# A change to a kernel

A Trainium2 kernel in raw Bass. Each change is traced through the code before it is run; then its result is given, and at the end why.

## The inputs

The reference program's inputs, by name, type and shape:

~~~text
x: float32 [16, 256, 512]
ctx_2048: float32 [16, 256, 512]
g_xattn: float32 [1]
g_ffn: float32 [1]
L0_xattn_ssm_kernel: float32 [32, 512]
L0_xattn_D: float32 [32]
L0_ffn_gate_up_packed: int32 [2816, 64]
L0_ffn_gate_up_scales: float16 [4, 2816]
L0_ffn_down_packed: int32 [512, 176]
L0_ffn_down_scales: float16 [11, 512]
~~~

## The kernel

This version passes the check below. Parts that the changes do not touch are left out, as marked.

~~~python
from contextlib import ExitStack
import concourse.bass as bass
from concourse import mybir
F32 = mybir.dt.float32
F16 = mybir.dt.float16
I32 = mybir.dt.int32
ALU = mybir.AluOpType
ACT = mybir.ActivationFunctionType
AX_X = mybir.AxisListType.X
AX_XY = mybir.AxisListType.XY
RMAX = bass.bass_isa.ReduceOp.max
P = 128
BATCH, CHANNELS, L = 16, 256, 512
HD = 8
HEADS = CHANNELS // HD
LB = L // P
QUAD = 4
ROWS = QUAD * P
INNER = 1408
IC = INNER // P
GU = 2 * IC
HALF = HD * 8
EXT = HALF + 32
PAIRS = 4 * HALF + 32
SLOTS_Z = 5
LN_EPS = 1e-5
RMS_EPS = 1e-6
TB = 2
DB = IC // 2 + 1
SIZES = [2, 2] + [QUAD] * ((HEADS - QUAD) // QUAD)
GROUPS = len(SIZES)
FIRST_HEAD = [sum(SIZES[:g]) for g in range(GROUPS + 1)]
GROUP_OF = [g for g in range(GROUPS) for _ in range(SIZES[g])]
X1_SLOTS = 9
BANKS = 3
TILE_TICKS = 4
STEP_TICKS = 3
TILES = GROUPS * GU
GROUP_TICKS = GU * TILE_TICKS
STEPS = {TILE_TICKS * at + 1 + STEP_TICKS * k: (at // GU, at % GU, k) for at in range(TILES) for k in range(LB)}
SCALED = {}
for _tick in sorted(STEPS):
    if STEPS[_tick][2] < LB - 1:
        SCALED[STEPS[_tick]] = len(SCALED) + 1
TICKS = {}
def place(tick, stage, *what):
    TICKS.setdefault(int(tick), []).append((stage,) + what)
for _at in range(GROUPS * IC):
    _tick = TILE_TICKS * (2 * _at + 1) + 1 + STEP_TICKS * (LB - 1)
    place(_tick, "make_h", _at // IC, _at % IC)
    place(_tick + 1, "h_high", _at // IC, _at % IC)
    place(_tick + 2, "h_low", _at // IC, _at % IC)
HEAD_TICKS = GROUP_TICKS // QUAD
WINDOWS = [None, None, 0, 34] + [GROUP_TICKS * (2 + n // QUAD) - 10 - (QUAD - n % QUAD) * HEAD_TICKS
                                 for n in range(HEADS - QUAD)]
WINDOWS.append(WINDOWS[-1] + HEAD_TICKS)
WINDOW = [(0, "add_attention", -1), (0, "load_taps", 1), (0, "conv", 0, 0, 0), (1, "weigh", 0, 0), (3, "sum", 0, 0), (2, "scale_c", 1),
          (3, "norm_scalars", -1), (4, "normalise", -1), (4, "conv", 0, 1, 0), (5, "conv", 0, 1, 1), (6, "weigh", 0, 1), (7, "sum", 0, 1),
          (6, "turn_c", 1), (1, "load_c", 2), (7, "take_c", 1), (7, "turn_x", -1), (8, "pairs", 1, 0), (8, "x_high", -1),
          (8, "conv", 0, 2, 0), (9, "conv", 0, 2, 1), (9, "x_low", -1), (10, "conv", 0, 2, 2), (10, "pairs", 1, 1),
          (11, "weigh", 0, 2), (12, "sum", 0, 2), (11, "high", 1, 0), (11, "make_q", 1), (12, "low", 1, 0), (13, "high", 1, 1),
          (2, "load_x", 2), (14, "conv", 0, 3, 0), (15, "turn_q", 1), (15, "conv", 0, 3, 1), (16, "take_q", 1),
          (15, "stats", 2), (15, "low", 1, 1), (16, "conv", 0, 3, 2), (17, "conv", 0, 3, 3), (18, "weigh", 0, 3), (19, "sum", 0, 3),
          (18, "scalars", 2), (21, "turn_out", 0)]
for _n in range(2, HEADS + 1):
    _wide = WINDOWS[_n + 1] - WINDOWS[_n] if _n < HEADS else HEAD_TICKS
    for _at, _stage, _shift, *_rest in WINDOW:
        _own = _n + _shift
        if _own < HEADS and (_shift >= 0 or _n > 2):
            place(WINDOWS[_n] + _at * _wide // HEAD_TICKS, _stage, _own, *_rest)
DOWN_CHUNKS = [0, 1, 2, 3, 5, 6, 7, 7, 10, 11, 11]
SQUARE_AT, MEAN_AT, FINISH_AT = 12, 13, 16
def place_down(tick, head, chunks, square, mean, finish):
    for c in range(IC):
        place(tick + chunks[c], "down", head, c)
    place(tick + square, "square_y", head)
    place(tick + mean, "y_scalars", head)
    place(tick + finish, "finish", head)
for _n in range(HEADS - QUAD):
    _g = GROUP_OF[_n]
    _i = _n - FIRST_HEAD[_g] + (0 if _g > 1 else 2 - _g)
    place_down(GROUP_TICKS * (_g + 1) + 8 + HEAD_TICKS * _i, _n, DOWN_CHUNKS, SQUARE_AT, MEAN_AT, FINISH_AT)
for _i in range(QUAD):
    place_down(GROUP_TICKS * GROUPS + 8 + IC * _i, HEADS - QUAD + _i, range(IC), IC, IC + 1, IC + 2)
LAST_TICK = max(TICKS) + 1
GATE_BATCHES = [(0, 2), (2, 2), (4, 2), (6, 2), (8, 2), (10, 1)]
DOWN_BATCHES = [(0, 2), (2, 2), (4, 2)]
MAX_COLS = 2 * 2 * P
GATE_AT = {4: 3, 13: 4, 22: 5}
DOWN_AT = {60: 0, 84: 1, 110: 2}
for _tick, _batch in GATE_AT.items():
    place(_tick, "unpack_gate", _batch)
for _tick, _batch in DOWN_AT.items():
    place(_tick, "unpack_down", _batch)
place(28, "split_scales")
place(32, "store_scales")
place(40, "spread_scales")
DOWN_STEPS = 2 * len(DOWN_BATCHES) + 4
def gate_words(batch):
    first, count = GATE_BATCHES[batch]
    return LB * first * 2 * P // 4, LB * count * 2 * P // 4
def columns(g):
    first = FIRST_HEAD[g] % QUAD
    return slice(first * P, (first + SIZES[g]) * P)
def wait(eng, sem, count):
    if not isinstance(count, int) or count > 0:
        eng.wait_ge(sem, count)
def flamingo_block(nc, x, ctx, g_xattn, g_ffn, taps, skip, gu_packed, gu_scales, dn_packed, dn_scales,
                   identity, out):
    with ExitStack() as es:
        def sb(name, shape, dt):
            return es.enter_context(nc.sbuf_tensor(name, shape, dt))
        def ps(name, shape, dt=F32):
            return es.enter_context(nc.psum_tensor(name, shape, dt))
        def sem(name):
            return es.enter_context(nc.semaphore(name))
        toeplitz = nc.dram_tensor("toeplitz_taps", [HEADS, 2, P + L], F16, kind="Internal").ap()
        tap_scale = nc.dram_tensor("tap_scale", [HEADS + QUAD, 1], F32, kind="Internal").ap()
        dn_rows = nc.dram_tensor("dn_rows", [2, IC, L], F16, kind="Internal").ap()
        w_gu = sb("w_gu", [P, LB, 2 * INNER], F16)
        w_dn = sb("w_dn", [P, 2, IC, L], F16)
        ident = sb("ident", [P, P], F32)
        x_in = sb("x_in", [P, 4, L], F32)
        c_in = sb("c_in", [P, 2, L], F32)
# ... lines 125 to 132 left out
        o_cols = sb("o_cols", [P, 2, LB, P], F32)
# ... lines 134 to 156 left out
        GW = LB * 2 * INNER // 4
        DW = DB * L // 4
        VW = LB * MAX_COLS // 4
        DN = TB * L // 4
# ... lines 161 to 174 left out
        def h_at(g, part, c, rows):
            if g < 2:
                return (first_h, second_h)[g][:, part, c, rows]
            if g % 2 == 0:
                return h_even[:, part, c, rows]
            return (odd_high, odd_low)[part][:, c, rows]
# ... lines 181 to 183 left out
        def col(n):
            return const[:, n:n + 1]
        sums = ps("gate_up", [P, BANKS, ROWS])
        y_sum = ps("y_sum", [P, L])
        conv_banks = [ps("conv", [P, 2, 512]), sums[:, 0:2]]
        def conv_home(head, n):
            return conv_banks[n % 2 if head < 2 else 0]
        def tile_bank(g, tile):
            return sums[:, (g * GU + tile) % BANKS, columns(g)]
        def y_home(head):
            spared = head - (HEADS - QUAD)
            return sums[:, spared - 1, :] if spared > 0 else y_sum[:, :]
        turn_a = ps("turn_a", [P, 512])
        turn_b = ps("turn_b", [P, 512])
        small_in, k_loaded, dn_loaded, scales_in = sem("small_in"), sem("k_loaded"), sem("dn_loaded"), sem("scales_in")
        gu_loaded = [sem(f"gu_loaded{n}") for n in range(2)]
        peaks_turned, peaks_wide = sem("peaks_turned"), sem("peaks_wide")
        x_loaded = [sem(f"x_loaded{n}") for n in range(4)]
        c_loaded = [sem(f"c_loaded{n}") for n in range(2)]
        t_loaded = [sem(f"t_loaded{n}") for n in range(2)]
        factor_loaded = sem("factor_loaded")
        taps_stored, factors_stored, ident_in = sem("taps_stored"), sem("factors_stored"), sem("ident_in")
        stored = [sem(f"stored{n}") for n in range(X1_SLOTS)]
        z_zeroed = sem("z_zeroed")
        zeroed, k_step, w_small, tanh_done = sem("zeroed"), sem("k_step"), sem("w_small"), sem("tanh_done")
        bits_done, w_scaled, scales_split, rows_stored = (
            sem("bits_done"), sem("w_scaled"), sem("scales_split"), sem("rows_stored"))
        step_ready, step_done, step_scaled = sem("step_ready"), sem("step_done"), sem("step_scaled")
        dn_spread = sem("dn_spread")
        c_peak, x_moments, c_clamped, x_aggr, c_pow, var_ready, c_recip = (
            sem("c_peak"), sem("x_moments"), sem("c_clamped"), sem("x_aggr"), sem("c_pow"), sem("var_ready"),
            sem("c_recip"))
        rs_ready, q_scale, q_affine, row_factor = sem("rs_ready"), sem("q_scale"), sem("q_affine"), sem("row_factor")
        c_rows_ready, q_rows_ready, c_turned, q_turned = (
            sem("c_rows_ready"), sem("q_rows_ready"), sem("c_turned"), sem("q_turned"))
        c_cols_ready, q_cols_ready, pairs_ready, pairs_hi, pairs_lo = (
            sem("c_cols_ready"), sem("q_cols_ready"), sem("pairs_ready"), sem("pairs_hi"), sem("pairs_lo"))
        conv_done, z_filled, o_ready = sem("conv_done"), sem("z_filled"), sem("o_ready")
        out_turned, x1_ready, x1_moments, x1_aggr, var2_ready, rs2_ready, xn_affine = (
            sem("out_turned"), sem("x1_ready"), sem("x1_moments"), sem("x1_aggr"), sem("var2_ready"),
            sem("rs2_ready"), sem("xn_affine"))
        xn_rows_ready, xn_turned, xn_hi, xn_lo = (
            sem("xn_rows_ready"), sem("xn_turned"), sem("xn_hi"), sem("xn_lo"))
        gate_done, up_done, silu_done, h_ready, h_hi, h_lo = (
            sem("gate_done"), sem("up_done"), sem("silu_done"), sem("h_ready"), sem("h_hi"), sem("h_lo"))
        y_done, squared, mean_square, y_rs, y_scale, out_ready = (
            sem("y_done"), sem("squared"), sem("mean_square"), sem("y_rs"), sem("y_scale"), sem("out_ready"))
        def small(head, c, n=1):
            return head_small[:, head % 4, c:c + n]
        def spread(ap, step, count):
            a = [list(pair) for pair in ap.ap]
            return bass.AP(tensor=ap.tensor, offset=ap.offset, ap=[a[0], a[1], [step, count], a[2]])
        block = es.enter_context(nc.Block())
        def rows_of(tensor, head, half):
            return tensor[8 * half:8 * half + 8, head * HD:head * HD + HD, :].rearrange("b i l -> i b l")
        def load_x(eng, head):
            wait(eng, x1_ready, head - 3)
            for half in range(2):
                eng.dma_start(x_in[64 * half:64 * half + 64, head % 4, :],
                              rows_of(x, head, half)).then_inc(x_loaded[head % 4], 16)
        @block.sync
        def _(sp):
            def load_c(head):
                wait(sp, c_turned, head - 1)
                for half in range(2):
                    sp.dma_start(c_in[64 * half:64 * half + 64, head % 2, :],
                                 rows_of(ctx, head, half)).then_inc(c_loaded[head % 2], 16)
            def load_taps(head):
                wait(sp, conv_done, (head - 1) * LB)
                first = toeplitz[head:head + 1, 0, 1:1 + L]
                windows = bass.AP(tensor=first.tensor, offset=first.offset, ap=[[1, P], [P + L, 2], [1, L]])
                sp.dma_start(t_in[:, head % 2, :, :], windows).then_inc(t_loaded[head % 2], 16)
            def load_factors():
                first = tap_scale[0:HEADS, 0:1]
                everywhere = bass.AP(tensor=first.tensor, offset=first.offset, ap=[[0, P], [1, HEADS]])
                sp.dma_start(tap_factor[:, :], everywhere).then_inc(factor_loaded, 16)
            def store(head):
                sp.wait_ge(out_ready, head + 1)
                for half in range(2):
                    sp.dma_start(rows_of(out, head, half),
                                 x1[64 * half:64 * half + 64, head % X1_SLOTS, :]).then_inc(stored[head % X1_SLOTS], 16)
            def store_scales():
                sp.wait_ge(scales_split, 5)
                sp.dma_start(dn_rows.rearrange("a g o -> a (g o)").rearrange("a (p c) -> p a c", p=P),
                             scale16[:, :, :]).then_inc(rows_stored, 16)
            def spread_scales():
                sp.wait_ge(rows_stored, 16)
                for part in range(2):
# ... lines 272 to 316 left out
            for n in range(X1_SLOTS):
                sp.wait_ge(stored[n], 32 * len(range(n, HEADS, X1_SLOTS)))
        @block.tensor
        def _(pe):
            turned = {"c": 0, "q": 0, "out": 0, "x": 0}
            def turn(bank, src, done):
                for b in range(LB):
                    mm = pe.transpose(bank[:, P * b:P * b + P], src[:, b], ident[:, :])
                mm.then_inc(done, 1)
            def turn_c(head):
                wait(pe, c_cols_ready, turned["c"] * 2)
                wait(pe, x1_ready, turned["out"])
                pe.wait_ge(c_rows_ready, head + 1)
                turn(turn_a, c_in[:, head % 2, :].rearrange("p (b t) -> p b t", b=LB), c_turned)
                turned["c"] += 1
            def turn_q(head):
                wait(pe, q_cols_ready, turned["q"] * 2)
                wait(pe, xn_lo, turned["x"])
                pe.wait_ge(q_rows_ready, head + 1)
                turn(turn_b, q_rows[:, :].rearrange("p (b t) -> p b t", b=LB), q_turned)
                turned["q"] += 1
            def turn_out(head):
                wait(pe, c_cols_ready, turned["c"] * 2)
                wait(pe, x1_ready, turned["out"])
                pe.wait_ge(o_ready, (head + 1) * LB)
                turn(turn_a, o_cols[:, head % 2], out_turned)
                turned["out"] += 1
            def turn_x(head):
                wait(pe, q_cols_ready, turned["q"] * 2)
                wait(pe, xn_lo, turned["x"])
                pe.wait_ge(xn_rows_ready, head + 1)
                turn(turn_b, xn_rows[:, :].rearrange("p (b t) -> p b t", b=LB), xn_turned)
                turned["x"] += 1
            def conv(head, n, b):
                if b == 0:
                    wait(pe, z_filled, (head * LB + n - (head < 2)) * 3)
                    if n == 0:
                        pe.wait_ge(t_loaded[head % 2], (head // 2 + 1) * 16)
                    if n % 2 == 0:
                        pe.wait_ge(pairs_lo, head * 2 + n // 2 + 1)
                for part, moving in ((0, (pair_hi, pair_lo)), (1, (pair_hi,))):
                    w = t_in[:, head % 2, part, (n - b) * P:(n - b + 1) * P]
                    for m in moving:
                        for half in range(2):
                            mm = pe.matmul(conv_home(head, n)[:, half, 0:PAIRS], w, m[:, head % 2, 2 * b + half, :],
                                           start=(b == 0 and part == 0 and m is pair_hi),
                                           stop=(b == n and part == 1))
                if b == n:
                    mm.then_inc(conv_done, 1)
            def gate_up_step(g, tile, k):
                at = g * GU + tile
                if k > 0:
                    pe.wait_ge(step_scaled, SCALED[g, tile, k - 1])
                else:
                    if tile == 0:
                        pe.wait_ge(xn_lo, FIRST_HEAD[g + 1])
                    if g == 0 and tile % 2 == 0:
                        pe.wait_ge(w_scaled, 1 + [first <= tile // 2 < first + count
                                                  for first, count in GATE_BATCHES].index(True))
                    if at >= BANKS:
                        pe.wait_ge(h_ready if (at - BANKS) % 2 else silu_done, (at - BANKS) // 2 + 1)
                bank = tile_bank(g, tile)
                w = w_gu[:, k, tile * P:(tile + 1) * P]
                pe.matmul(bank, w, xn_cols[:, g % 2, 0, k, columns(g)], start=(k == 0), stop=False,
                          skip_group_check=(k > 0))
                mm = pe.matmul(bank, w, xn_cols[:, g % 2, 1, k, columns(g)], start=False, stop=True,
                               skip_group_check=(k > 0))
                if k < LB - 1:
                    mm.then_inc(step_done, 1)
                elif tile % 2:
                    mm.then_inc(up_done, 1)
                else:
                    mm.then_inc(gate_done, 1)
            def down(head, c):
                g = GROUP_OF[head]
                s = head - FIRST_HEAD[g]
                if c == 0:
                    if head == 0:
                        pe.wait_ge(w_scaled, len(GATE_BATCHES) + DOWN_STEPS)
                    if head <= HEADS - QUAD:
                        wait(pe, out_ready, head)
                    elif head == HEADS - QUAD + 1:
                        pe.wait_ge(silu_done, GROUPS * IC)
                        pe.wait_ge(h_ready, GROUPS * IC)
                if s == 0:
                    pe.wait_ge(h_lo, g * IC + c + 1)
                bank = y_home(head)
                rows = slice(s * P, s * P + P)
                pe.matmul(bank, h_at(g, 0, c, rows), w_dn[:, 0, c, :], start=(c == 0), stop=False)
                pe.matmul(bank, h_at(g, 0, c, rows), w_dn[:, 1, c, :], start=False, stop=False)
                mm = pe.matmul(bank, h_at(g, 1, c, rows), w_dn[:, 0, c, :], start=False, stop=(c == IC - 1))
                if c == IC - 1:
                    mm.then_inc(y_done, 1)
            pe.wait_ge(ident_in, 16)
            turn_c(0)
            turn_q(0)
            turn_c(1)
            for n in range(3):
                for b in range(n + 1):
                    conv(0, n, b)
            turn_q(1)
            for b in range(LB):
                conv(0, 3, b)
            pe.wait_ge(q_cols_ready, 4)
            pe.wait_ge(w_small, 2)
            pe.transpose(turn_b[0:32, 0:P], peaks_at[:, :], ident[:, :]).then_inc(peaks_turned, 1)
            turn_out(0)
            conv(1, 0, 0)
            pe.wait_ge(peaks_wide, 2)
            pe.transpose(turn_b[:, P:P + 32], peaks_row[:, 0:P], ident[0:32, 0:32]).then_inc(peaks_turned, 1)
            conv(1, 1, 0)
            conv(1, 1, 1)
            pe.wait_ge(w_small, 3)
            turn_x(0)
            for b in range(3):
                conv(1, 2, b)
            turn_c(2)
            for b in range(LB):
                conv(1, 3, b)
            turn_q(2)
            turn_out(1)
            turn_x(1)
            for tick in range(LAST_TICK):
                step = STEPS.get(tick)
                if step:
                    gate_up_step(*step)
                for stage, *what in TICKS.get(tick, []):
                    if stage == "conv":
                        conv(*what)
                    elif stage == "turn_c":
                        turn_c(*what)
                    elif stage == "turn_q":
                        turn_q(*what)
                    elif stage == "turn_out":
                        turn_out(*what)
                    elif stage == "turn_x":
                        turn_x(*what)
                    elif stage == "down":
                        down(*what)
        @block.scalar
        def _(act):
            def scale_c(head):
                act.wait_ge(c_recip, head + 1)
                act.activation(c_in[:, head % 2, :], c_in[:, head % 2, :], ACT.Copy,
                               scale=small(head, CREC)).then_inc(c_rows_ready, 1)
            def make_q(head):
                wait(act, q_turned, head)
                act.wait_ge(q_affine, head + 1)
                act.activation(q_rows[:, :], x_in[:, head % 4, :], ACT.Identity, scale=small(head, QS),
                               bias=small(head, QB)).then_inc(q_rows_ready, 1)
            def extend(dst, bank, done, scale):
                src = bank[:, :].rearrange("p (g c) -> p g c", c=HALF)
                act.activation(dst[:, :, 0:HALF], src, ACT.Copy, scale=scale).then_inc(done, 1)
                act.activation(dst[:, :, HALF:EXT], src[:, :, 0:EXT - HALF], ACT.Copy, scale=scale).then_inc(done, 1)
            def take_c(head):
                wait(act, pairs_ready, head * 4)
                act.wait_ge(c_turned, head + 1)
                extend(c_cols, turn_a, c_cols_ready, 32.0)
            def take_q(head):
                wait(act, z_filled, (head - 1) * LB * 3)
                act.wait_ge(q_turned, head + 1)
                extend(q_cols[:, head % 2], turn_b, q_cols_ready, 1.0)
            def pairs_high(head, n):
                if n == 0:
                    wait(act, conv_done, (head - 1) * LB)
                act.wait_ge(pairs_ready, head * 4 + 2 * n + 2)
                act.activation(pair_hi[:, head % 2, 4 * n:4 * n + 4, :], pair32[:, 4 * n:4 * n + 4, :],
                               ACT.Copy).then_inc(pairs_hi, 1)
            def normalise(head):
                wait(act, xn_turned, head)
                act.wait_ge(xn_affine, head + 1)
                act.activation(xn_rows[:, :].rearrange("p (t k m) -> p t k m", t=LB, k=2),
                               x1[:, head % X1_SLOTS, :].rearrange("p (t m k) -> p t k m", t=LB, k=2),
                               ACT.Identity, scale=small(head, RS2),
                               bias=small(head, QB2)).then_inc(xn_rows_ready, 1)
            def x_high(head):
                act.wait_ge(xn_turned, head + 1)
                at = head % QUAD * P
                act.activation(xn_cols[:, GROUP_OF[head] % 2, 0, :, at:at + P],
                               turn_b[:, :].rearrange("p (b r) -> p b r", b=LB), ACT.Copy).then_inc(xn_hi, 1)
            def silu(g, u):
                pair = g * IC + u
                if pair >= 2:
                    act.wait_ge(h_lo, pair - 1)
                act.wait_ge(gate_done, pair + 1)
                act.activation(silu_g[:, pair % 2, columns(g)], tile_bank(g, 2 * u), ACT.Silu,
                               scale=step_scale[:, LB - 1, u:u + 1]).then_inc(silu_done, 1)
            def rescale(g, tile, k):
                u, up = tile // 2, tile % 2
                if g == 0 and tile == 0 and k == 0:
                    act.wait_ge(step_ready, 6)
                act.wait_ge(step_done, SCALED[g, tile, k])
                bank = tile_bank(g, tile)
                act.activation(bank, bank, ACT.Copy,
                               scale=step_scale[:, k, up * IC + u:up * IC + u + 1]).then_inc(step_scaled, 1)
            def h_high(g, u):
                pair = g * IC + u
                if u == 0 and g >= 2:
                    act.wait_ge(y_done, FIRST_HEAD[g - 1])
                act.wait_ge(h_ready, pair + 1)
                act.activation(h_at(g, 0, u, slice(0, SIZES[g] * P)), silu_g[:, pair % 2, columns(g)],
                               ACT.Copy).then_inc(h_hi, 1)
            def square_y(head):
                wait(act, squared, head * 2)
                wait(act, mean_square, head - 1)
                act.wait_ge(y_done, head + 1)
                act.activation(square[:, :], y_home(head), ACT.Square,
                               scale=L ** -0.5, accum_out=tile_small[:, head % 2, 0:1]).then_inc(squared, 2)
            load_x(act, 0)
            act.dma_start(ident[:, :], identity).then_inc(ident_in, 16)
            act.dma_start(gate_scales[:, :, :], gu_scales).then_inc(scales_in, 16)
            act.dma_start(scales[:, :], dn_scales).then_inc(scales_in, 16)
            head_words = gate_words(0)[1]
            act.dma_start(packed_gu[:, 0:head_words], gu_packed[:, 0:head_words]).then_inc(gu_loaded[0], 16)
            scale_c(0)
            take_c(0)
            make_q(0)
            take_q(0)
            scale_c(1)
            pairs_high(0, 0)
            pairs_high(0, 1)
            take_c(1)
            act.dma_start(packed_gu[:, head_words:GW], gu_packed[:, head_words:GW]).then_inc(gu_loaded[1], 16)
            act.dma_start(packed_dn, dn_packed).then_inc(dn_loaded, 16)
            act.wait_ge(small_in, 32)
            act.activation(col(TANH_X), col(TANH_X), ACT.Tanh).then_inc(tanh_done, 1)
            act.activation(col(TANH_F), col(TANH_F), ACT.Tanh).then_inc(tanh_done, 1)
            make_q(1)
            take_q(1)
            pairs_high(1, 0)
            pairs_high(1, 1)
            normalise(0)
            x_high(0)
            scale_c(2)
            make_q(2)
            take_c(2)
            take_q(2)
            pairs_high(2, 0)
            pairs_high(2, 1)
            normalise(1)
            x_high(1)
            for tick in range(LAST_TICK):
                step = STEPS.get(tick)
                if step:
                    g, tile, k = step
                    if k < LB - 1:
                        rescale(g, tile, k)
                    elif tile % 2 == 0:
                        silu(g, tile // 2)
                for stage, *what in TICKS.get(tick, []):
                    if stage == "scale_c":
                        scale_c(*what)
                    elif stage == "make_q":
                        make_q(*what)
                    elif stage == "take_c":
                        take_c(*what)
                    elif stage == "take_q":
                        take_q(*what)
                    elif stage == "high":
                        pairs_high(*what)
                    elif stage == "normalise":
                        normalise(*what)
                    elif stage == "x_high":
                        x_high(*what)
                    elif stage == "square_y":
                        square_y(*what)
# ... lines 583 to 585 left out
        def _(pool):
            def pairs(head, n):
                if n == 0:
                    wait(pool, pairs_hi, head * 2)
                    wait(pool, pairs_lo, head * 2)
                    pool.wait_ge(c_cols_ready, head * 2 + 2)
                g = slice(4 * n, 4 * n + 4)
                first = c_cols[:, g, 0:HALF]
                pool.tensor_tensor(pair32[:, g, 0:4 * HALF].rearrange("p g (d c) -> p g d c", d=4),
                                   spread(first, 0, 4), spread(first, 8, 4), ALU.mult).then_inc(pairs_ready, 1)
                pool.tensor_tensor(pair32[:, g, 4 * HALF:PAIRS], c_cols[:, g, 0:32], c_cols[:, g, 32:64],
                                   ALU.mult).then_inc(pairs_ready, 1)
            def pairs_low(head, n):
                pool.wait_ge(pairs_hi, head * 2 + n + 1)
                g = slice(4 * n, 4 * n + 4)
                pool.tensor_tensor(pair_lo[:, head % 2, g, :], pair32[:, g, :], pair_hi[:, head % 2, g, :],
                                   ALU.subtract).then_inc(pairs_lo, 1)
            def q_scalars(head):
                pool.wait_ge(var_ready, 2 * head + 2)
                pool.tensor_tensor(small(head, RS), small(head, VE), col(MINUS_HALF), ALU.pow).then_inc(rs_ready, 1)
                pool.wait_ge(c_recip, head + 1)
                pool.wait_ge(rs_ready, head + 1)
                pool.tensor_tensor(small(head, QS), small(head, RS), small(head, CPOW), ALU.mult).then_inc(q_scale, 1)
                pool.wait_ge(q_scale, head + 1)
                pool.tensor_tensor(small(head, QB), small(head, NEG), small(head, QS), ALU.mult).then_inc(q_affine, 1)
            def attention_factor(head):
                if head == 0:
                    pool.wait_ge(factor_loaded, 16)
                pool.wait_ge(c_recip, head + 1)
                pool.tensor_tensor(small(head, RF), small(head, CPOW), tap_factor[:, head:head + 1],
                                   ALU.mult).then_inc(row_factor, 1)
            def norm_scalars(head):
                pool.wait_ge(var2_ready, 2 * head + 2)
                pool.tensor_tensor(small(head, RS2), small(head, VE2), col(MINUS_HALF), ALU.pow).then_inc(rs2_ready, 1)
                pool.wait_ge(rs2_ready, head + 1)
                pool.tensor_tensor(small(head, QB2), small(head, NEG2), small(head, RS2), ALU.mult).then_inc(xn_affine, 1)
            def h_low(g, u):
                pair = g * IC + u
                pool.wait_ge(h_hi, pair + 1)
                rows = slice(0, SIZES[g] * P)
                pool.tensor_tensor(h_at(g, 1, u, rows), silu_g[:, pair % 2, columns(g)], h_at(g, 0, u, rows),
                                   ALU.subtract).then_inc(h_lo, 1)
            def y_scalars(head):
                pool.wait_ge(squared, 2 * head + 2)
                pool.tensor_tensor(tile_small[:, head % 2, 1:2], tile_small[:, head % 2, 0:1], col(EPS3),
                                   ALU.add).then_inc(mean_square, 1)
                pool.wait_ge(mean_square, head + 1)
                pool.tensor_tensor(tile_small[:, head % 2, 2:3], tile_small[:, head % 2, 1:2], col(MINUS_HALF),
                                   ALU.pow).then_inc(y_rs, 1)
                wait(pool, out_ready, head - 1)
                pool.wait_ge(y_rs, head + 1)
                pool.tensor_tensor(tile_small[:, head % 2, 3:4], tile_small[:, head % 2, 2:3], col(TANH_F),
                                   ALU.mult).then_inc(y_scale, 1)
# ... lines 639 to 678 left out
        def _(dve):
            def stats(head):
                n = head
                dve.wait_ge(c_loaded[head % 2], (head // 2 + 1) * 32)
                dve.tensor_reduce(small(head, PEAK), c_in[:, head % 2, :], AX_X, ALU.max,
                                  apply_absolute_value=True).then_inc(c_peak, 1)
                dve.wait_ge(x_loaded[head % 4], (head // 4 + 1) * 32)
                dve.bn_stats(bn[:, 0, :], x_in[:, head % 4, :]).then_inc(x_moments, 1)
                dve.wait_ge(x_moments, n + 1)
                dve.wait_ge(c_peak, n + 1)
                dve.tensor_scalar(small(head, PEAK), small(head, PEAK), 2.0 ** -60, None, ALU.max).then_inc(c_clamped, 1)
                dve.bn_aggr(small(head, MEAN, 2), bn[:, 0, :]).then_inc(x_aggr, 1)
                dve.wait_ge(c_clamped, n + 1)
                dve.tensor_scalar(small(head, CPOW).bitcast(I32), small(head, PEAK).bitcast(I32), 0x7F800000, None,
                                  ALU.bitwise_and).then_inc(c_pow, 1)
                dve.wait_ge(x_aggr, n + 1)
                dve.tensor_scalar(small(head, NEG), small(head, MEAN), -1.0, None, ALU.mult).then_inc(var_ready, 1)
                dve.tensor_scalar(small(head, VE), small(head, VAR), LN_EPS, 1024.0, ALU.add, ALU.mult).then_inc(var_ready, 1)
                dve.wait_ge(c_pow, n + 1)
                dve.reciprocal(small(head, CREC), small(head, CPOW)).then_inc(c_recip, 1)
            def weigh(head, n):
                m = head * LB + n
                if n == 0:
                    dve.wait_ge(q_cols_ready, head * 2 + 2)
                wait(dve, o_ready, m - 1)
                dve.wait_ge(conv_done, m + 1)
                conv_bank = conv_home(head, n)
                y = conv_bank[:, :, 0:HALF]
                ql = q_cols[:, head % 2, 2 * n:2 * n + 2, 0:HALF]
                first, second = z[:, n % 2, :, :, 0], z[:, n % 2, :, :, 1]
                dve.tensor_tensor(spread(first[:, :, 0:HALF], 2 * (HALF + 8), 4), spread(y, HALF, 4), spread(ql, 0, 4),
                                  ALU.mult).then_inc(z_filled, 1)
                dve.tensor_tensor(spread(second[:, :, 0:HALF], 2 * HALF, 3),
                                  spread(conv_bank[:, :, HALF:2 * HALF], HALF, 3),
                                  spread(q_cols[:, head % 2, 2 * n:2 * n + 2, 8:8 + HALF], 8, 3),
                                  ALU.mult).then_inc(z_filled, 1)
                dve.tensor_tensor(spread(second[:, :, 3 * HALF:3 * HALF + 32], 2 * 32, 2),
                                  spread(conv_bank[:, :, 4 * HALF:PAIRS], 0, 2),
                                  spread(q_cols[:, head % 2, 2 * n:2 * n + 2, 32:64], 32, 2),
                                  ALU.mult).then_inc(z_filled, 1)
            def sum_terms(head, n):
                m = head * LB + n
                if n == 0:
                    wait(dve, out_turned, head - 1)
                dve.wait_ge(z_filled, 3 * m + 3)
                dve.tensor_reduce(o_cols[:, head % 2, n, :].rearrange("p (g c) -> p g c", g=2),
                                  z[:, n % 2].rearrange("p g (s c) w -> p g c s w", s=SLOTS_Z), AX_XY,
                                  ALU.add).then_inc(o_ready, 1)
            def add_attention(head):
                n = head
                wait(dve, stored[head % X1_SLOTS], head // X1_SLOTS * 32)
                dve.wait_ge(row_factor, n + 1)
                dve.wait_ge(out_turned, n + 1)
                dve.scalar_tensor_tensor(x1[:, head % X1_SLOTS, :], turn_a[:, :], small(head, RF), x_in[:, head % 4, :],
                                         ALU.mult, ALU.add).then_inc(x1_ready, 1)
                dve.wait_ge(x1_ready, n + 1)
                dve.bn_stats(bn[:, 1, :], x1[:, head % X1_SLOTS, :]).then_inc(x1_moments, 1)
                dve.wait_ge(x1_moments, n + 1)
                dve.tensor_copy(small(head, VE2), small(head, VE2))
                dve.bn_aggr(small(head, MEAN2, 2), bn[:, 1, :]).then_inc(x1_aggr, 1)
                dve.wait_ge(x1_aggr, n + 1)
                dve.tensor_scalar(small(head, NEG2), small(head, MEAN2), -1.0, None, ALU.mult).then_inc(var2_ready, 1)
                dve.tensor_scalar(small(head, VE2), small(head, VAR2), LN_EPS, 2.0 ** -16, ALU.add,
                                  ALU.mult).then_inc(var2_ready, 1)
            def x_low(head):
                dve.wait_ge(xn_hi, head + 1)
                at, parity = head % QUAD * P, GROUP_OF[head] % 2
                dve.tensor_tensor(xn_cols[:, parity, 1, :, at:at + P],
                                  turn_b[:, :].rearrange("p (b r) -> p b r", b=LB),
                                  xn_cols[:, parity, 0, :, at:at + P], ALU.subtract).then_inc(xn_lo, 1)
            def make_h(g, u):
                pair = g * IC + u
                dve.wait_ge(up_done, pair + 1)
                dve.wait_ge(silu_done, pair + 1)
                rows = silu_g[:, pair % 2, columns(g)]
                dve.scalar_tensor_tensor(rows, tile_bank(g, 2 * u + 1), step_scale[:, LB - 1, IC + u:IC + u + 1], rows,
                                         ALU.mult, ALU.mult).then_inc(h_ready, 1)
            def finish(head):
                dve.wait_ge(y_scale, head + 1)
                rows = x1[:, head % X1_SLOTS, :]
                dve.scalar_tensor_tensor(rows, y_home(head), tile_small[:, head % 2, 3:4], rows, ALU.mult,
                                         ALU.add).then_inc(out_ready, 1)
# ... lines 761 to 789 left out
            def gate_weights(batch):
                first, count = GATE_BATCHES[batch]
                at, n = gate_words(batch)
                dve.wait_ge(gu_loaded[batch > 0], 16)
                if batch > 0:
                    dve.wait_ge(w_scaled, batch)
                words, size, sign = packed_gu[:, at:at + n], sizes[0][:, 0:n], signs[0][:, 0:n]
                dve.tensor_scalar(words[64:P], words[64:P], 4, None, ALU.logical_shift_right).then_inc(bits_done, 1)
                dve.wait_ge(bits_done, bits[0] + 1)
                dve.tensor_scalar(size, words, 0x07070707, None, ALU.bitwise_and).then_inc(bits_done, 1)
                dve.tensor_scalar(sign, words, 3, 0x40404040, ALU.logical_shift_left,
                                  ALU.bitwise_and).then_inc(bits_done, 1)
                dve.wait_ge(bits_done, bits[0] + 3)
                dve.tensor_tensor(size, size, sign, ALU.bitwise_or).then_inc(bits_done, 1)
                dve.wait_ge(bits_done, bits[0] + 4)
                half = count * P // 2
                for late in range(2):
                    start = first * P + late * half
                    dve.tensor_scalar(gate_words_out[:, :, start:start + half], size.rearrange("p (b j) -> p b j", b=LB),
                                      1 if late else 9, -0x71FF7200, ALU.logical_shift_left,
                                      ALU.bitwise_and).then_inc(bits_done, 1)
                bits[0] += 6
                dve.wait_ge(bits_done, bits[0])
                cols = slice(first * 2 * P, (first + count) * 2 * P)
                dve.tensor_scalar(w_gu[:, :, cols], w_gu[:, :, cols], 2.0 ** 14, None, ALU.mult).then_inc(w_scaled, 1)
            def down_weights(batch):
# ... lines 816 to 824 left out
                for part in range(2):
# ... lines 826 to 832 left out
                    if last:
                        for k in range(2):
                            rows = slice(64 * k, 64 * k + 64)
                            dve.tensor_tensor(w_dn[rows, part, IC - 1, :], values[rows, 1, k, :],
                                              dn_scale[rows, part, DB - 1, :], ALU.mult).then_inc(w_scaled, 1)
            def split_scales():
                normed, rest, scaled = (scale_parts[:, n, :] for n in (0, 1, 2))
                dve.tensor_scalar(normed, scales[:, :], col(NORM_D), None, ALU.mult).then_inc(scales_split, 1)
# ... lines 841 to 870 left out
            dve.tensor_tensor(kp_split[:, 1, :], kp[:, :], kp_split[:, 0, :], ALU.subtract).then_inc(k_step, 1)
            stats(1)
            dve.wait_ge(scales_in, 32)
            dve.tensor_reduce(peaks_at[:, 0:1], gate_scales[:, :, :], AX_XY, ALU.max,
                              apply_absolute_value=True).then_inc(w_small, 1)
            dve.tensor_reduce(peaks_at[:, 1:2], scales[:, :], AX_X, ALU.max, apply_absolute_value=True).then_inc(w_small, 1)
            gate_weights(0)
            dve.wait_ge(z_zeroed, 1)
            weigh(0, 0)
            sum_terms(0, 0)
            dve.wait_ge(tanh_done, 2)
            dve.tensor_scalar(k_small[:, 3:4], k_small[:, 4:5], const[0:HEADS, TANH_X:TANH_X + 1], 2.0 ** -10, ALU.mult,
                              ALU.mult).then_inc(k_step, 1)
            weigh(0, 1)
            sum_terms(0, 1)
            dve.tensor_scalar(gate_zeros[:, :, :], gate_scales[:, :, :], 0.0, 2.0 ** -64, ALU.is_equal,
                              ALU.mult).then_inc(step_ready, 1)
            weigh(0, 2)
            sum_terms(0, 2)
            dve.wait_ge(step_ready, 1)
            dve.tensor_tensor(gate_s[:, :, :], gate_scales[:, :, :], gate_zeros[:, :, :], ALU.add).then_inc(step_ready, 1)
            weigh(0, 3)
            sum_terms(0, 3)
            dve.wait_ge(step_ready, 2)
            dve.reciprocal(gate_zeros[:, 0:LB - 1, :], gate_s[:, 1:LB, :]).then_inc(step_ready, 1)
            dve.wait_ge(peaks_turned, 1)
            dve.tensor_reduce(peaks_row[:, P:P + 1], turn_b[0:32, 0:P], AX_X, ALU.max).then_inc(peaks_wide, 1)
            dve.wait_ge(step_ready, 3)
            dve.tensor_tensor(step_scale[:, 0:LB - 1, :], gate_s[:, 0:LB - 1, :], gate_zeros[:, 0:LB - 1, :],
                              ALU.mult).then_inc(step_ready, 1)
            dve.wait_ge(peaks_wide, 1)
            wide = peaks_row[:, P:P + 1]
            wide = bass.AP(tensor=wide.tensor, offset=wide.offset, ap=[list(wide.ap[0]), [0, P]])
            dve.tensor_copy(peaks_row[:, 0:P], wide).then_inc(peaks_wide, 1)
            dve.tensor_scalar(step_scale[:, LB - 1, 0:IC], gate_s[:, LB - 1, 0:IC], 2.0 ** -8, None,
                              ALU.mult).then_inc(step_ready, 1)
            add_attention(0)
            peaks, powers, recips = (const[:, n:n + 2] for n in (PEAK_W, POW_W, REC_W))
            dve.wait_ge(peaks_turned, 2)
            dve.tensor_scalar(peaks, turn_b[:, P:P + 2], 2.0 ** -24, None, ALU.max).then_inc(w_small, 1)
            weigh(1, 0)
            stats(2)
            sum_terms(1, 0)
            dve.wait_ge(w_small, 3)
            dve.tensor_scalar(powers.bitcast(I32), peaks.bitcast(I32), 0x7F800000, None,
                              ALU.bitwise_and).then_inc(w_small, 1)
            dve.wait_ge(w_small, 4)
            dve.reciprocal(recips, powers).then_inc(w_small, 1)
            weigh(1, 1)
            sum_terms(1, 1)
            dve.wait_ge(w_small, 5)
            dve.tensor_scalar(col(NORM_D), col(REC_D), 2.0 ** 14, None, ALU.mult).then_inc(w_small, 1)
            dve.tensor_scalar(col(H_S), col(REC_W), col(REC_W), 2.0 ** -18, ALU.mult, ALU.mult).then_inc(w_small, 1)
            dve.tensor_scalar(col(INV), col(REC_W), col(REC_W), col(REC_D), ALU.mult, ALU.mult).then_inc(w_small, 1)
            x_low(0)
            dve.wait_ge(w_small, 8)
            dve.tensor_scalar(col(INV2), col(INV), 2.0 ** -10, None, ALU.mult).then_inc(w_small, 1)
            dve.tensor_scalar(step_scale[:, LB - 1, IC:GU], gate_s[:, LB - 1, IC:GU], col(H_S), None,
                              ALU.mult).then_inc(step_ready, 1)
            weigh(1, 2)
            sum_terms(1, 2)
            dve.wait_ge(w_small, 9)
            dve.tensor_scalar(col(EPS3), col(INV2), col(INV2), RMS_EPS, ALU.mult, ALU.mult).then_inc(w_small, 1)
            weigh(1, 3)
            sum_terms(1, 3)
            add_attention(1)
            gate_weights(1)
            x_low(1)
            gate_weights(2)
            stats(3)
            dve.wait_ge(w_small, 10)
            for tick in range(LAST_TICK):
                for stage, *what in TICKS.get(tick, []):
                    if stage == "make_h":
                        make_h(*what)
                    elif stage == "weigh":
                        weigh(*what)
                    elif stage == "sum":
                        sum_terms(*what)
                    elif stage == "add_attention":
                        add_attention(*what)
# ... lines 952 to 963 left out
def kernel(x, ctx_2048, g_xattn, g_ffn, L0_xattn_ssm_kernel, L0_xattn_D, L0_ffn_gate_up_packed, L0_ffn_gate_up_scales,
# ... lines 965 to 972 left out
    def byte_columns(words):
        return np.ascontiguousarray(words).view(np.uint8).T
    def interleaved(columns):
        half = columns.shape[-1] // 2
        return np.stack([columns[..., :half], columns[..., half:]], axis=-1).reshape(columns.shape)
# ... lines 978 to 985 left out
    def packed_words(columns):
        return np.ascontiguousarray(columns).view(np.int32)
# ... lines 988 to 1003 left out
    aps = [nc.dram_tensor(n, a.shape, mybir.dt.from_np(a.dtype), kind="ExternalInput").ap() for n, a in arrays.items()]
    out = nc.dram_tensor("out", (BATCH, CHANNELS, L), F32, kind="ExternalOutput").ap()
# ... lines 1006 to 1009 left out
~~~

## The check

Each version is built for the chip and then run in the instruction-level simulator with its race detector on. The run must end, and the outputs must be finite and agree with the reference within bounds. A version can fail by a data race, a semaphore race, a deadlock, NaN or inf, wrong values, a read of memory that it has not written, or a refusal by the build. The simulator fills memory that was never written with NaN and refuses most reads of bytes that still belong to an earlier tile.

## Change 1, to the kernel above

~~~diff
--- before.py
+++ after.py
@@ -32,6 +32,7 @@
 FIRST_HEAD = [sum(SIZES[:g]) for g in range(GROUPS + 1)]
 GROUP_OF = [g for g in range(GROUPS) for _ in range(SIZES[g])]
 X1_SLOTS = 9
+EARLY = 4
 BANKS = 3
 TILE_TICKS = 4
 STEP_TICKS = 3
@@ -66,6 +67,8 @@
     _wide = WINDOWS[_n + 1] - WINDOWS[_n] if _n < HEADS else HEAD_TICKS
     for _at, _stage, _shift, *_rest in WINDOW:
         _own = _n + _shift
+        if _own < EARLY and _stage == "sum":
+            _stage = "gather"
         if _own < HEADS and (_shift >= 0 or _n > 2):
             place(WINDOWS[_n] + _at * _wide // HEAD_TICKS, _stage, _own, *_rest)
 DOWN_CHUNKS = [0, 1, 2, 3, 5, 6, 7, 7, 10, 11, 11]
@@ -87,14 +90,14 @@
 DOWN_BATCHES = [(0, 2), (2, 2), (4, 2)]
 MAX_COLS = 2 * 2 * P
 GATE_AT = {4: 3, 13: 4, 22: 5}
-DOWN_AT = {60: 0, 84: 1, 110: 2}
+DOWN_AT = {40: 0, 56: 1, 72: 2}
 for _tick, _batch in GATE_AT.items():
     place(_tick, "unpack_gate", _batch)
 for _tick, _batch in DOWN_AT.items():
     place(_tick, "unpack_down", _batch)
-place(28, "split_scales")
-place(32, "store_scales")
-place(40, "spread_scales")
+place(14, "split_scales")
+place(18, "store_scales")
+place(26, "spread_scales")
 DOWN_STEPS = 2 * len(DOWN_BATCHES) + 4
 def gate_words(batch):
     first, count = GATE_BATCHES[batch]
@@ -218,7 +221,7 @@
             sem("c_rows_ready"), sem("q_rows_ready"), sem("c_turned"), sem("q_turned"))
         c_cols_ready, q_cols_ready, pairs_ready, pairs_hi, pairs_lo = (
             sem("c_cols_ready"), sem("q_cols_ready"), sem("pairs_ready"), sem("pairs_hi"), sem("pairs_lo"))
-        conv_done, z_filled, o_ready = sem("conv_done"), sem("z_filled"), sem("o_ready")
+        conv_done, z_filled, gathered, o_ready = sem("conv_done"), sem("z_filled"), sem("gathered"), sem("o_ready")
         out_turned, x1_ready, x1_moments, x1_aggr, var2_ready, rs2_ready, xn_affine = (
             sem("out_turned"), sem("x1_ready"), sem("x1_moments"), sem("x1_aggr"), sem("var2_ready"),
             sem("rs2_ready"), sem("xn_affine"))
@@ -341,6 +344,15 @@
                 pe.wait_ge(o_ready, (head + 1) * LB)
                 turn(turn_a, o_cols[:, head % 2], out_turned)
                 turned["out"] += 1
+            def gather(head, n):
+                m = head * LB + n
+                wait(pe, o_ready, m - LB + 1)
+                pe.wait_ge(z_filled, (m + 1) * 3)
+                terms = [(s, w) for s in range(SLOTS_Z) for w in range(2) if (s, w) != (SLOTS_Z - 1, 1)]
+                for at, (s, w) in enumerate(terms):
+                    mm = pe.matmul(y_sum[:, n * P:n * P + P], ident[:, :], z[:, n % 2, :, s * HALF:s * HALF + HALF, w],
+                                   start=(at == 0), stop=(at == len(terms) - 1))
+                mm.then_inc(gathered, 1)
             def turn_x(head):
                 wait(pe, q_cols_ready, turned["q"] * 2)
                 wait(pe, xn_lo, turned["x"])
@@ -393,6 +405,7 @@
                 if c == 0:
                     if head == 0:
                         pe.wait_ge(w_scaled, len(GATE_BATCHES) + DOWN_STEPS)
+                        pe.wait_ge(o_ready, EARLY * LB)
                     if head <= HEADS - QUAD:
                         wait(pe, out_ready, head)
                     elif head == HEADS - QUAD + 1:
@@ -411,29 +424,39 @@
             turn_c(0)
             turn_q(0)
             turn_c(1)
-            for n in range(3):
-                for b in range(n + 1):
-                    conv(0, n, b)
+            conv(0, 0, 0)
+            conv(0, 1, 0)
+            conv(0, 1, 1)
+            gather(0, 0)
+            for b in range(3):
+                conv(0, 2, b)
             turn_q(1)
+            gather(0, 1)
             for b in range(LB):
                 conv(0, 3, b)
             pe.wait_ge(q_cols_ready, 4)
             pe.wait_ge(w_small, 2)
             pe.transpose(turn_b[0:32, 0:P], peaks_at[:, :], ident[:, :]).then_inc(peaks_turned, 1)
-            turn_out(0)
+            gather(0, 2)
+            gather(0, 3)
             conv(1, 0, 0)
             pe.wait_ge(peaks_wide, 2)
             pe.transpose(turn_b[:, P:P + 32], peaks_row[:, 0:P], ident[0:32, 0:32]).then_inc(peaks_turned, 1)
+            turn_out(0)
             conv(1, 1, 0)
             conv(1, 1, 1)
+            gather(1, 0)
+            for b in range(3):
+                conv(1, 2, b)
+            gather(1, 1)
+            turn_c(2)
             pe.wait_ge(w_small, 3)
             turn_x(0)
-            for b in range(3):
-                conv(1, 2, b)
-            turn_c(2)
             for b in range(LB):
                 conv(1, 3, b)
+            gather(1, 2)
             turn_q(2)
+            gather(1, 3)
             turn_out(1)
             turn_x(1)
             for tick in range(LAST_TICK):
@@ -449,6 +472,8 @@
                         turn_q(*what)
                     elif stage == "turn_out":
                         turn_out(*what)
+                    elif stage == "gather":
+                        gather(*what)
                     elif stage == "turn_x":
                         turn_x(*what)
                     elif stage == "down":
@@ -522,6 +547,11 @@
                 act.wait_ge(y_done, head + 1)
                 act.activation(square[:, :], y_home(head), ACT.Square,
                                scale=L ** -0.5, accum_out=tile_small[:, head % 2, 0:1]).then_inc(squared, 2)
+            def take_sums(head, n):
+                if n == 0:
+                    wait(act, out_turned, head - 1)
+                act.wait_ge(gathered, head * LB + n + 1)
+                act.activation(o_cols[:, head % 2, n, :], y_sum[:, n * P:n * P + P], ACT.Copy).then_inc(o_ready, 1)
             load_x(act, 0)
             act.dma_start(ident[:, :], identity).then_inc(ident_in, 16)
             act.dma_start(gate_scales[:, :, :], gu_scales).then_inc(scales_in, 16)
@@ -542,16 +572,24 @@
             act.activation(col(TANH_X), col(TANH_X), ACT.Tanh).then_inc(tanh_done, 1)
             act.activation(col(TANH_F), col(TANH_F), ACT.Tanh).then_inc(tanh_done, 1)
             make_q(1)
+            take_sums(0, 0)
             take_q(1)
+            take_sums(0, 1)
             pairs_high(1, 0)
             pairs_high(1, 1)
-            normalise(0)
-            x_high(0)
+            take_sums(0, 2)
+            take_sums(0, 3)
             scale_c(2)
             make_q(2)
+            take_sums(1, 0)
+            normalise(0)
+            take_sums(1, 1)
             take_c(2)
+            x_high(0)
+            pairs_high(2, 0)
+            take_sums(1, 2)
             take_q(2)
-            pairs_high(2, 0)
+            take_sums(1, 3)
             pairs_high(2, 1)
             normalise(1)
             x_high(1)
@@ -564,7 +602,9 @@
                     elif tile % 2 == 0:
                         silu(g, tile // 2)
                 for stage, *what in TICKS.get(tick, []):
-                    if stage == "scale_c":
+                    if stage == "gather":
+                        take_sums(*what)
+                    elif stage == "scale_c":
                         scale_c(*what)
                     elif stage == "make_q":
                         make_q(*what)
@@ -877,20 +917,16 @@
             gate_weights(0)
             dve.wait_ge(z_zeroed, 1)
             weigh(0, 0)
-            sum_terms(0, 0)
             dve.wait_ge(tanh_done, 2)
             dve.tensor_scalar(k_small[:, 3:4], k_small[:, 4:5], const[0:HEADS, TANH_X:TANH_X + 1], 2.0 ** -10, ALU.mult,
                               ALU.mult).then_inc(k_step, 1)
             weigh(0, 1)
-            sum_terms(0, 1)
             dve.tensor_scalar(gate_zeros[:, :, :], gate_scales[:, :, :], 0.0, 2.0 ** -64, ALU.is_equal,
                               ALU.mult).then_inc(step_ready, 1)
             weigh(0, 2)
-            sum_terms(0, 2)
             dve.wait_ge(step_ready, 1)
             dve.tensor_tensor(gate_s[:, :, :], gate_scales[:, :, :], gate_zeros[:, :, :], ALU.add).then_inc(step_ready, 1)
             weigh(0, 3)
-            sum_terms(0, 3)
             dve.wait_ge(step_ready, 2)
             dve.reciprocal(gate_zeros[:, 0:LB - 1, :], gate_s[:, 1:LB, :]).then_inc(step_ready, 1)
             dve.wait_ge(peaks_turned, 1)
@@ -910,14 +946,12 @@
             dve.tensor_scalar(peaks, turn_b[:, P:P + 2], 2.0 ** -24, None, ALU.max).then_inc(w_small, 1)
             weigh(1, 0)
             stats(2)
-            sum_terms(1, 0)
             dve.wait_ge(w_small, 3)
             dve.tensor_scalar(powers.bitcast(I32), peaks.bitcast(I32), 0x7F800000, None,
                               ALU.bitwise_and).then_inc(w_small, 1)
             dve.wait_ge(w_small, 4)
             dve.reciprocal(recips, powers).then_inc(w_small, 1)
             weigh(1, 1)
-            sum_terms(1, 1)
             dve.wait_ge(w_small, 5)
             dve.tensor_scalar(col(NORM_D), col(REC_D), 2.0 ** 14, None, ALU.mult).then_inc(w_small, 1)
             dve.tensor_scalar(col(H_S), col(REC_W), col(REC_W), 2.0 ** -18, ALU.mult, ALU.mult).then_inc(w_small, 1)
@@ -928,11 +962,9 @@
             dve.tensor_scalar(step_scale[:, LB - 1, IC:GU], gate_s[:, LB - 1, IC:GU], col(H_S), None,
                               ALU.mult).then_inc(step_ready, 1)
             weigh(1, 2)
-            sum_terms(1, 2)
             dve.wait_ge(w_small, 9)
             dve.tensor_scalar(col(EPS3), col(INV2), col(INV2), RMS_EPS, ALU.mult, ALU.mult).then_inc(w_small, 1)
             weigh(1, 3)
-            sum_terms(1, 3)
             add_attention(1)
             gate_weights(1)
             x_low(1)
~~~

### Trace

1. The hunks in order.
 - `EARLY = 4`; the "sum" stages of heads 2 and 3 are renamed "gather".
 - `DOWN_AT` moves to 40/56/72; `split_scales`, `store_scales` and `spread_scales` move to 14/18/26.
 - New semaphore `gathered`.
 - PE `gather(head, n)`: nine matmuls of `ident` against `z[:, n % 2]` into `y_sum` columns n*128..n*128+127.
 - `down(0, 0)` also waits `o_ready` 16.
 - The PE prologue is reordered with gathers; PE dispatch gains "gather".
 - ACT `take_sums` copies `y_sum` columns to `o_cols` and increments `o_ready`; the ACT prologue is reordered, with dispatch.
 - DVE loses eight `sum_terms` calls.

2. Do the nine terms equal the old reduction? `weigh` writes `first` in four runs of 64 at offsets 0, 72, 144, 216, ending at 280, and `second` at 0, 64, 128 and 192..255. Slot 4 of w=1 (256..319) is never written after zeroing, and it is the one dropped. The other nine (s, w) pairs cover the rest. Each operand selects 2 groups of 64, so 128 columns, matching `o_cols[:, head % 2, n, :]`. The zeros are ordered: DVE waits `z_zeroed` before `weigh(0, 0)`, and PE waits `z_filled`. The declaration of `z` is left out, so its dtype cannot be read; the output is F32 in PSUM with 128 columns, within one bank.

3. Removed waits: `sum_terms` carried `out_turned >= head - 1` and `z_filled >= 3m + 3`. The first is in `take_sums` (n == 0), the second in `gather`. Reuse of z: `weigh` m waits `o_ready >= m - 1`, so `take_sums` m-2 has finished, and that waited `gathered >= m - 1`. For m=2 the count is 1, after gather 0. Slot reuse is safe.

4. Does `o_ready` get mixed increments from ACT and DVE? Heads 0..3 give 16 from ACT; `sum_terms(4, 0)` is the first from DVE. Windows start at 0, 34, 78, 100. In window 4, `add_attention(3)` at offset 0 precedes `weigh(4, 0)`. It waits `out_turned >= 4`, and `turn_out(3)` waits `o_ready >= 16`. All sixteen ACT increments therefore precede DVE's first. The `down` wait for 16 at tick 96+44=140 is met by ACT's sixteen. Closed.

5. Can the prologue deadlock? PE: `gather(0, 0)` needs z_filled 3 from `weigh(0, 0)`, which needs conv_done 1. `turn_q(1)` needs `make_q(1)`, ahead of `take_sums(0, 0)` on ACT. `gather(0, 1)` needs z_filled 6; `weigh(0, 1)` has o_ready count 0. `weigh(0, 2)` needs o_ready 1, and ACT gets there after `make_q(1)`. `weigh(0, 3)` needs o_ready 2, after `take_q(1)`, whose `turn_q(1)` is already issued. `turn_out(0)` needs o_ready 4 and c_cols_ready 4; `add_attention(0)` follows it. `weigh(1, 0)` and `stats(2)` then free `scale_c(2)`.

6. Head 1: `gather(1, 0)` needs 15, `gather(1, 1)` needs 18, and `weigh(1, 1)` needs o_ready 4. `turn_c(2)` needs c_rows_ready 3 and x1_ready 1. `turn_x(0)` needs `normalise(0)`, which is before `take_sums(1, 1)`. `x_high(0)` frees `x_low(0)`, then `weigh(1, 2)` (o_ready 5), then `gather(1, 2)`. `turn_q(2)` needs xn_lo 1. `gather(1, 3)` needs 24, with `weigh(1, 3)` at o_ready 6. `turn_out(1)` needs 8. No cycle on the printed lines; Pool's prologue is left out.

7. Ticks for head 2: weigh at 1, gather at 4; weigh 9, gather 10; weigh 17, gather 18; weigh 27, gather 29; turn_out 32. Head 3 has width 44: gathers at 40, 48, 58, 72 and turn_out at 76. Each wait looks to an earlier or equal tick, in a workable order.

8. Is reuse of a `y_sum` column safe by bytes? `wait(pe, o_ready, m - LB + 1)`: for m=4 the count is 1, so `take_sums(0, 0)` has read columns 0..127. For m=15 it is 12. Same bytes are ordered. `start=(at == 0)` clears the bits of the whole bank, but data already finished stays, and no other group is open in that bank.

9. Is the bank ordered, and not only the bytes? `y_sum = ps("y_sum", [P, L])` is 512 fp32, 2 KiB, one bank. `gather` m writes it on PE while `take_sums` m-1 reads it on ACT, in other columns but all the same partitions. The Trainium skill's PSUM page says two engines in one bank × quadrant collide even at disjoint columns, and that ordering must be by bank.

10. What orders `take_sums` m-1 before `gather` m? `gather` waits o_ready m-3. Through z_filled 3(m+1) it inherits `weigh` m, which waits o_ready m-1, meaning only `take_sums` m-2. Take m=3: PE issues `gather(0, 2)` then at once `gather(0, 3)`. The second has o_ready count 0 and z_filled 12; `weigh(0, 3)` needs o_ready 2, so `take_sums(0, 1)`. `take_sums(0, 2)` starts on gathered 3 and nothing makes PE wait for it.

11. Could another wait close it? Between m=0 and m=1 PE has conv(0, 2) and `turn_q(1)`, whose latest ACT product is `make_q(1)`, before `take_sums(0, 0)`. Between m=1 and m=2 PE waits q_cols_ready 4, from `take_q(1)`, which is before `take_sums(0, 1)`. Between m=2 and m=3 PE has nothing. Between m=6 and m=7 `turn_q(2)` waits q_rows_ready 3 and xn_lo 1, both from ACT work before `take_sums(1, 2)`. These pairs are unordered. In the tick loop a later `step_scaled` wait usually orders the pair, so the exposure is the prologue.

12. Moved scale work: `split_scales` at 14, store 18, spread 26 and unpack 40 keep their mutual order, and store waits `scales_split` 5. The bodies and buffer views are left out in part, so aliasing of their scratch cannot be judged.

13. Weighing: values, z reuse, `o_ready` counts and progress hold. The first fault expected is the ACT read of `y_sum` against the next PE gather into the same bank, unordered from `take_sums(0, 0)` against `gather(0, 1)` and plainest at `gather(0, 3)`. The remaining doubt is whether the detector judges disjoint columns of one bank; the forecast is a PSUM bank conflict.

Verdict before the run: it fails with a data race (chance of passing: 36 in 100).

### Result

The version failed with a data race.

~~~text
PsumBankConflict: PSUM bank conflict (core 0): PE WRITE(y_sum) and the earlier Activation READ(y_sum) both use PSUM bank 3, partitions 0-31, and nothing orders them: the earlier instruction is Activation instruction #23 and engine PE is only synchronized with Activation instructions through #22.
Prior Instruction I-7251 : ACT Activation wait:S[gathered]>=1 out=[dt.float32@o_cols_set:[[1024, 128], [1, 128]]] in=[dt.float32@y_sum_set:[[512, 128], [1, 128]], 0, 1, 0] func=ActivationFunctionType.Copy  update:S[o_ready]++1
Current Instruction I-499 :  PE Matmult wait:S[z_filled]>=6 out=[dt.float32@y_sum_set+128:[[512, 128], [1, 128]]] in=[dt.float32@z_set+1280:[[2560, 128], [640, 2], [2, 64]], dt.float32@ident_set:[[128, 128], [1, 128]]] start_tensor_calc=True stop_tensor_calc=False tile_size=(128, 128) tile_position=(0, 0) 
~~~

## Trying a fix

Steps 9 to 11 found this. The writer with `z_filled` >= 6 at `y_sum_set+128` is `gather(0, 1)`; Activation #23, waiting `gathered` >= 1, is `take_sums(0, 0)`; PE knows only through #22. Each `gather` must wait for all m earlier `o_ready` increments.

~~~diff
--- before.py
+++ after.py
@@ -347,5 +347,5 @@
             def gather(head, n):
                 m = head * LB + n
-                wait(pe, o_ready, m - LB + 1)
+                wait(pe, o_ready, m)
                 pe.wait_ge(z_filled, (m + 1) * 3)
                 terms = [(s, w) for s in range(SLOTS_Z) for w in range(2) if (s, w) != (SLOTS_Z - 1, 1)]
~~~

Count m means `take_sums` m-1 has left the bank before `gather` m writes it, in the prologue and in the ticks alike. The new risk is a cycle: `gather(0, 3)` now needs `pairs_high(1, 1)`, and `gather(1, 3)` needs `pairs_high(2, 0)`. Their printed producers are issued earlier, but Pool's prologue is left out. `down(0, 0)` already waits for 16. The moved scale work could hide a second fault. Chance of passing: 82 in 100.

The patched version passed the check.

The pass confirms that `wait(pe, o_ready, m)` removes the bank conflict and adds no deadlock, so the forecast's doubt about Pool's left-out prologue is settled for this program; the patched version was not run on a chip. It cures the fault. The overlap of one `gather` with the copy before it is given up, as sharing the one bank of `y_sum` requires. No printed line needs the same mending.

## Why change 1 failed

The rule that decides the case is the one in the Trainium skill's PSUM page: accesses of two engines to one bank and quadrant must be ordered even at disjoint columns. By that page an actual overlap on a chip raises `PSUM_COLLISION` and can return wrong data, so the fault can matter on a chip; the failing version was not run on one. Before the change only `down` wrote `y_sum`, guarded by `out_ready`.

The trace in hindsight. The forecast was right, and steps 9 to 11 decided it.

One general phrase in step 10 is too wide: "meaning only `take_sums` m-2". At m = 4, `add_attention(0)` stands before `weigh(1, 0)` and brings in `o_ready` 4, so `take_sums` 3. At m = 6, `x_low(0)` stands before `weigh(1, 2)` and waits for `x_high(0)`, which follows `take_sums(1, 1)`. For the other gathers of the prologue, m = 1, 2, 3, 5 and 7, it holds.

The message settles the doubt of step 13, since disjoint columns are judged by bank, and that of step 2: `z` is float32. Steps 5, 6 and 12 rested partly on left-out lines; the pass of the patched version supports both the progress and the moved scale work.

To carry over. When a change makes one engine fill parts of a PSUM bank while another drains earlier parts, check that each write is ordered after every earlier read of the same bank and quadrant, not just after the read of its own columns.
